# Ordering of the next block's tile-0 feature step against the expert-choice step on the Vector engine

A Trainium2 kernel in raw Bass, reviewed for correctness before it was run.

## The reference

~~~python
import numpy as np
import jax
import jax.numpy as jnp
def _softmax(x, axis=-1):
    return jax.nn.softmax(x, axis=axis)
def _gelu(x):
    return jax.nn.gelu(x, approximate=True)
def _silu(x):
    return jax.nn.silu(x)
def _sigmoid(x):
    return jax.nn.sigmoid(x)
def _layernorm(x, axis=-1, eps=1e-05):
    m = jnp.mean(x, axis=axis, keepdims=True)
    v = jnp.var(x, axis=axis, keepdims=True)
    return (x - m) / jnp.sqrt(v + eps)
def _scatter_add(tgt, idx, src, axis=0):
    return tgt.at[idx].add(src)
def _segment_sum(src, seg, n):
    return jax.ops.segment_sum(src, seg, n)
kernel_name = 'mk_seq_preln_d1_jaxref_r4_48b1ac'
def setup_inputs(seed: int=0):
    np.random.seed(seed)
    _w = jnp.asarray
    def _L0_attn_setup():
        import jax, jax.numpy as jnp
        import numpy as np
        B, N, D, H = (4, 1024, 256, 16)
        HD = D // H
        MLP = 4 * D
        def _ln(x, w, b):
            m = x.mean(-1, keepdims=True)
            v = x.var(-1, keepdims=True)
            return (x - m) / jnp.sqrt(v + 1e-05) * w + b
        key = jax.random.key(seed)
        ks = jax.random.split(key, 12)
        s = 1.0 / np.sqrt(D)
        sm = 1.0 / np.sqrt(MLP)
        return {'q_x': jax.random.normal(ks[0], (B, N, D), jnp.float32), 'ln1_w': jnp.ones((D,), jnp.float32), 'ln1_b': jnp.zeros((D,), jnp.float32), 'wq': jax.random.normal(ks[1], (D, D), jnp.float32) * s, 'bq': jnp.zeros((D,), jnp.float32), 'wk': jax.random.normal(ks[2], (D, D), jnp.float32) * s, 'bk': jnp.zeros((D,), jnp.float32), 'wv': jax.random.normal(ks[3], (D, D), jnp.float32) * s, 'bv': jnp.zeros((D,), jnp.float32), 'wo': jax.random.normal(ks[4], (D, D), jnp.float32) * s, 'bo': jnp.zeros((D,), jnp.float32), 'ln2_w': jnp.ones((D,), jnp.float32), 'ln2_b': jnp.zeros((D,), jnp.float32), 'fc_w': jax.random.normal(ks[5], (D, MLP), jnp.float32) * s, 'fc_b': jnp.zeros((MLP,), jnp.float32), 'proj_w': jax.random.normal(ks[6], (MLP, D), jnp.float32) * sm, 'proj_b': jnp.zeros((D,), jnp.float32)}
    _L0_attn_in = _L0_attn_setup()
    def _L0_ffn_setup():
        import jax, jax.numpy as jnp
        import numpy as np
        B, T, D = (4, 1024, 256)
        E = 8
        TOP_K = 2
        FFN = 768
        HALF = FFN // 2
        def _kaiming_uniform(key, shape, fan_in):
            bound = 1.0 / np.sqrt(fan_in)
            return jax.random.uniform(key, shape, jnp.float32, -bound, bound)
        key = jax.random.key(seed)
        ks = jax.random.split(key, 7)
        x = jax.random.normal(ks[0], (B, T, D), jnp.float32)
        gate_w = _kaiming_uniform(ks[1], (E, D), D) * 0.01
        w_up = _kaiming_uniform(ks[2], (E, FFN, D), D)
        w_down = _kaiming_uniform(ks[3], (E, D, HALF), HALF)
        sg_gate = _kaiming_uniform(ks[4], (HALF, D), D)
        sg_up = _kaiming_uniform(ks[5], (HALF, D), D)
        sg_down = _kaiming_uniform(ks[6], (D, HALF), HALF)
        return {'x': x, 'gate_w': gate_w, 'w_up': w_up, 'w_down': w_down, 'sg_gate': sg_gate, 'sg_up': sg_up, 'sg_down': sg_down}
    _L0_ffn_in = _L0_ffn_setup()
    _d = {'L0_attn_q_x': _L0_attn_in['q_x'], 'L0_attn_ln1_w': _L0_attn_in['ln1_w'], 'L0_attn_ln1_b': _L0_attn_in['ln1_b'], 'L0_attn_wq': _L0_attn_in['wq'], 'L0_attn_bq': _L0_attn_in['bq'], 'L0_attn_wk': _L0_attn_in['wk'], 'L0_attn_bk': _L0_attn_in['bk'], 'L0_attn_wv': _L0_attn_in['wv'], 'L0_attn_bv': _L0_attn_in['bv'], 'L0_attn_wo': _L0_attn_in['wo'], 'L0_attn_bo': _L0_attn_in['bo'], 'L0_attn_ln2_w': _L0_attn_in['ln2_w'], 'L0_attn_ln2_b': _L0_attn_in['ln2_b'], 'L0_attn_fc_w': _L0_attn_in['fc_w'], 'L0_attn_fc_b': _L0_attn_in['fc_b'], 'L0_attn_proj_w': _L0_attn_in['proj_w'], 'L0_attn_proj_b': _L0_attn_in['proj_b'], 'L0_ffn_gate_w': _L0_ffn_in['gate_w'], 'L0_ffn_w_up': _L0_ffn_in['w_up'], 'L0_ffn_w_down': _L0_ffn_in['w_down'], 'L0_ffn_sg_gate': _L0_ffn_in['sg_gate'], 'L0_ffn_sg_up': _L0_ffn_in['sg_up'], 'L0_ffn_sg_down': _L0_ffn_in['sg_down']}
    _x0 = _d['L0_attn_q_x']
    _d['L0_attn_q_x'] = jax.random.normal(jax.random.fold_in(jax.random.key(seed), 1), (16, 512, 256), dtype=_x0.dtype)
    del _x0
    return _d
def reference(L0_attn_q_x, L0_attn_ln1_w, L0_attn_ln1_b, L0_attn_wq, L0_attn_bq, L0_attn_wk, L0_attn_bk, L0_attn_wv, L0_attn_bv, L0_attn_wo, L0_attn_bo, L0_attn_ln2_w, L0_attn_ln2_b, L0_attn_fc_w, L0_attn_fc_b, L0_attn_proj_w, L0_attn_proj_b, L0_ffn_gate_w, L0_ffn_w_up, L0_ffn_w_down, L0_ffn_sg_gate, L0_ffn_sg_up, L0_ffn_sg_down):
    def _L0_attn_ref(q_x, ln1_w, ln1_b, wq, bq, wk, bk, wv, bv, wo, bo, ln2_w, ln2_b, fc_w, fc_b, proj_w, proj_b):
        import jax, jax.numpy as jnp
        import numpy as np
        B, N, D, H = (4, 1024, 256, 16)
        HD = D // H
        MLP = 4 * D
        def _ln(x, w, b):
            m = x.mean(-1, keepdims=True)
            v = x.var(-1, keepdims=True)
            return (x - m) / jnp.sqrt(v + 1e-05) * w + b
        b, n, c = q_x.shape
        xn = _ln(q_x, ln1_w, ln1_b)
        q = (xn @ wq + bq).reshape(b, n, H, HD).transpose(0, 2, 1, 3)
        k = (xn @ wk + bk).reshape(b, n, H, HD).transpose(0, 2, 1, 3)
        v = (xn @ wv + bv).reshape(b, n, H, HD).transpose(0, 2, 1, 3)
        fq = jax.nn.elu(q) + 1.0
        fk = jax.nn.elu(k) + 1.0
        kv = jnp.einsum('bhnd,bhne->bnde', fk, v)
        qkv = jnp.einsum('bhnd,bnde->bhne', fq, kv)
        k_sum = fk.sum(axis=1)
        qk = jnp.einsum('bhnd,bnd->bhn', fq, k_sum)
        attn = qkv / (qk[..., None] + 1e-06)
        attn = attn.transpose(0, 2, 1, 3).reshape(b, n, c)
        attn = attn @ wo + bo
        x = q_x + attn
        h = _ln(x, ln2_w, ln2_b)
        h = jax.nn.gelu(h @ fc_w + fc_b, approximate=False)
        return x + (h @ proj_w + proj_b)
    def _L0_ffn_ref(x, gate_w, w_up, w_down, sg_gate, sg_up, sg_down):
        import jax, jax.numpy as jnp
        import numpy as np
        B, T, D = (4, 1024, 256)
        E = 8
        TOP_K = 2
        FFN = 768
        HALF = FFN // 2
        def _kaiming_uniform(key, shape, fan_in):
            bound = 1.0 / np.sqrt(fan_in)
            return jax.random.uniform(key, shape, jnp.float32, -bound, bound)
        b, t, d = x.shape
        xf = x.reshape(b * t, d)
        N = xf.shape[0]
        logits = xf @ gate_w.T
        topk_logits, topk_idx = jax.lax.top_k(logits, TOP_K)
        topk_w = jax.nn.softmax(topk_logits.astype(jnp.float32), axis=-1).astype(x.dtype)
        comb = jnp.zeros((N, E), x.dtype).at[jnp.arange(N)[:, None], topk_idx].add(topk_w)
        wg = w_up[:, :HALF, :]
        wu = w_up[:, HALF:, :]
        out = jnp.zeros_like(xf)
        for e in range(E):
            g = xf @ wg[e].T
            u = xf @ wu[e].T
            y = jax.nn.silu(g) * u @ w_down[e].T
            out = out + comb[:, e:e + 1] * y
        shared = jax.nn.silu(xf @ sg_gate.T) * (xf @ sg_up.T) @ sg_down.T
        return (shared + out).reshape(b, t, d)
    x = L0_attn_q_x
    x = x + _L0_attn_ref(_layernorm(x, axis=-1), L0_attn_ln1_w, L0_attn_ln1_b, L0_attn_wq, L0_attn_bq, L0_attn_wk, L0_attn_bk, L0_attn_wv, L0_attn_bv, L0_attn_wo, L0_attn_bo, L0_attn_ln2_w, L0_attn_ln2_b, L0_attn_fc_w, L0_attn_fc_b, L0_attn_proj_w, L0_attn_proj_b)
    x = x + _L0_ffn_ref(_layernorm(x, axis=-1), L0_ffn_gate_w, L0_ffn_w_up, L0_ffn_w_down, L0_ffn_sg_gate, L0_ffn_sg_up, L0_ffn_sg_down)
    return x
_drawn_inputs = setup_inputs
def setup_inputs(seed=0):
    import zlib
    import numpy as np
    out = dict(_drawn_inputs(seed))
    spreads = {'L0_attn_ln1_w': (1.0, 0.2),
     'L0_attn_ln1_b': (0.0, 0.652),
     'L0_attn_bq': (0.0, 0.8),
     'L0_attn_bk': (0.0, 0.8),
     'L0_attn_bv': (0.0, 0.565),
     'L0_attn_bo': (0.0, 0.1),
     'L0_attn_ln2_w': (1.0, 0.2),
     'L0_attn_ln2_b': (0.0, 0.1),
     'L0_attn_fc_b': (0.0, 0.1),
     'L0_attn_proj_b': (0.0, 0.1)}
    factors = {'L0_attn_wq': 3.189}
    for name, (base, spread) in spreads.items():
        noise = np.random.default_rng([zlib.crc32(name.encode()), seed]).standard_normal(out[name].shape)
        drawn = base * np.exp(spread * noise) if base else spread * noise
        out[name] = jnp.asarray(drawn.astype(out[name].dtype))
    for name, factor in factors.items():
        out[name] = (out[name] * factor).astype(out[name].dtype)
    return out
~~~

## The kernel before

This version failed with a data race:

~~~text
RaceCondition: Single-core race (core 0)
WRITE(p_q0) without proper synchronization with prior op READ(p_q0) which is DVE instruction #158, but this WRITE is only synchronized with DVE instructions through #157.
Prior Instruction I-1945 : DVE TensorScalarPtr wait:S[qkv_taken]>=9 out=[dt.float32@fqk_pool_set:[[512, 128], [1, 512]]] in=[dt.float32@eqk0_set:[[512, 128], [1, 512]], 1, dt.float32@p_q0_set:[[512, 128], [1, 512]]] op0=AluOpType.min reverse0=False op1=AluOpType.max reverse1=False apply_transpose=False is_tensor_scalar_addr=False is_scalar_tensor_tensor=True is_tensor_tensor_scan=False negate_second_output=False  update:S[feat_ready]++1
Current Instruction I-1952 : DVE TensorReduce out=[dt.float32@p_q0_set+320:[[512, 128], [1, 4]]] in=[dt.float32@p_b1_set:[[512, 128], [8, 4], [1, 8]]] op=AluOpType.max axis=AxisListType.X negate=True  update:S[dve_done]++1
~~~

Parts that the change does not touch are left out, as marked.

~~~python
from contextlib import ExitStack
import concourse.bass as bass
from concourse import mybir
FP32 = mybir.dt.float32
BF16 = mybir.dt.bfloat16
INT32 = mybir.dt.int32
UINT32 = mybir.dt.uint32
ALU = mybir.AluOpType
ACT = mybir.ActivationFunctionType
AX = mybir.AxisListType
P = 128
TOKENS = 16 * 512
D = 256
KC = D // P
HEADS = 16
HD = D // HEADS
MLP = 4 * D
FCH = MLP // P
EXPERTS = 8
HALF = 384
HCH = HALF // P
TPB = 4
BLOCK = TPB * P
BLOCKS = TOKENS // BLOCK
EPS = 1e-5
REGION = TOKENS + P
SORTED_TILES = 2 * TOKENS // P + EXPERTS - 1
SPARE_TILES = EXPERTS
ROW = D + 4
C_TOK, C_W0, C_W1, C_E0 = D, D + 1, D + 2, D + 3
EXW = KC * 2 * HALF + HCH * D
POOL_TILE = 3
DVE_HEADS = 12
POOL_HEADS = HEADS - DVE_HEADS
ORDER = (POOL_TILE, 0, 1, 2)
POOL_STEPS, DVE_STEPS = 21, 77
HE = HD + 1
def build(nc, x, wqkv, b_tok, ln1w, ln1b, ln2w, ln2b, wo, fc_w, fc_b, proj_w, gate_w, sg_up, sg_down,
          experts, out):
    ctx = ExitStack()
    with ctx:
        def sb(name, shape, dt=FP32):
            return ctx.enter_context(nc.sbuf_tensor(name, shape, dt))
        def sem(name):
            return ctx.enter_context(nc.semaphore(name))
        x_blk = x.rearrange("(b t p) d -> b p t d", t=TPB, p=P)
        out_blk = out[0:TOKENS, :].rearrange("(b t p) d -> b p t d", t=TPB, p=P)
        rows_sorted = nc.dram_tensor("rows_sorted", [EXPERTS * REGION + SPARE_TILES * P, ROW], FP32,
# ... lines 49 to 138 left out
        def bank(name):
            return ctx.enter_context(nc.psum_tensor(name, [P, 512], FP32))
# ... lines 141 to 159 left out
        LOGITS, RANKS = 0, 2 * TPB * EXPERTS
# ... lines 161 to 176 left out
        qkv_taken = sem("qkv_taken")
        feat_ready = sem("feat_ready")
        pq_free = sem("pq_free")
        pool_v_used = sem("pool_v_used")
# ... lines 181 to 241 left out
        def wait(eng, s, value):
            if not isinstance(value, int) or value > 0:
                eng.wait_ge(s, value)
        def stand_alone(eng):
            eng.sem_inc(waits_passed, 1)
        class Chain:
# ... lines 248 to 269 left out
        FIRST, LAST = 3, BLOCKS
        block = ctx.enter_context(nc.Block())
        @block.sync
        def _(sp):
# ... lines 274 to 287 left out
            def body(c, core, stage_b, tail):
                if stage_b:
                    wait(sp, x1_read, c - 1)
                    sp.dma_start(xres[:], x_blk[bass.ds(c - 1, 1)].rearrange("b p t d -> p (b t) d")
                                 ).then_inc(xres_loaded, 16)
                if core and (not isinstance(c, int) or c < BLOCKS - 1):
                    wait(sp, xT_psum, 4 * (c + 1))
                    sp.dma_start(xin[:], x_blk[bass.ds(c + 1, 1)].rearrange("b p t d -> p (b t) d")
# ... lines 296 to 334 left out
        def _(pool):
# ... lines 336 to 374 left out
            def scatter(c):
                wait(pool, slots_ready, c - 1)
                stand_alone(pool)
                done(g.tensor_scalar(tok[:], tok[:], float(BLOCK), None, ALU.add))
                stand_alone(pool)
                done(g.tensor_copy(rows[:, :, C_TOK], tok[:]))
                stand_alone(pool)
                for s in range(2):
                    for t in range(TPB):
# ... lines 384 to 391 left out
            def body(c, core, stage_b, tail):
                if tail and (core or stage_b):
                    gate_shared(c)
                if core:
                    wait(pool, feat_ready, 4 * c + 1)
                    done(g.tensor_tensor(
                        prod_pool[:].rearrange("p (h d e) -> p h d e", h=HEADS, d=HD),
# ... lines 399 to 435 left out
            def add(k, j):
# ... lines 437 to 443 left out
                wait(pool, added[1 - j], before)
                stand_alone(pool)
                pool.indirect_dma_start(out=out[:, :],
                                        out_offset=bass.IndirectOffsetOnAxis(ap=tok_i[j], axis=0),
# ... lines 448 to 457 left out
        def _(act):
# ... lines 459 to 467 left out
            def take_qkv(c, u):
                n = 4 * c + u
                wait(act, qkv_psum, n + 1)
                wait(act, feat_ready, n - 1)
                a.activation(eqk[u % 2][:], p_qk[u % 2][:], ACT.Exp, bias=neg_1[:, 0:1])
                if u == 0:
# ... lines 474 to 498 left out
            def body(c, core, stage_b, tail):
                more = core and (not isinstance(c, int) or c < BLOCKS - 1)
                if core:
                    take_x(c, 2)
# ... lines 503 to 607 left out
        def _(dve):
# ... lines 609 to 614 left out
            def averages(mv):
                done.sync()
                stand_alone(dve)
                for t in range(TPB):
                    done.later(v.bn_aggr(mv[:, t, :], st6[:, t, :]))
                done.sync()
            def ln1_stats(b):
                wait(dve, xin_loaded, 16 * (b + 1))
                stats(lambda t: xin[:, t, :], mv_a)
                done.later(v.tensor_scalar(sq_a[:, 0, :], mv_a[:, :, 1], 1.0, EPS, ALU.mult, ALU.add))
                v.tensor_scalar(sq_a[:, 1, :], mv_a[:, :, 1], 1.0 + EPS, EPS * EPS,
                                              ALU.mult, ALU.add).then_inc(ln1_var, 1)
            def ln1_scales(b):
                wait(dve, ln1_std, b + 1)
                done(v.reciprocal(rs_a[:, 0:2], sq_a[:]))
                v.scalar_tensor_tensor(rs_a[:, 2:4], mv_a[:, :, 0].unsqueeze(1).to_broadcast([P, 2, TPB]), -1.0,
                                       rs_a[:, 0:2], ALU.mult, ALU.mult).then_inc(ln1_scale, 1)
            def scales_b(std, scale, c):
                wait(dve, std, c)
                done(v.reciprocal(rs_b[:, 0], sq_b[:]))
                v.scalar_tensor_tensor(rs_b[:, 1, :], mv_b[:, :, 0], -1.0, rs_b[:, 0, :],
                                                     ALU.mult, ALU.mult).then_inc(scale, 1)
            def keep_scales(c):
                wait(dve, a_ready, TPB * c)
                wait(dve, ln1_scale, c + 1)
                v.tensor_reduce(a_scale[:], rs_a[:, 0:4:2].unsqueeze(3), AX.X, ALU.add).then_inc(scale_ready, 1)
            def features(c, u):
                n = 4 * c + u
                wait(dve, qkv_taken, n + 1)
                out = fqk_pool if u == 0 else p_qk[u % 2]
                v.scalar_tensor_tensor(out[:], eqk[u % 2][:], 1.0, p_qk[u % 2][:], ALU.min, ALU.max
                                       ).then_inc(feat_ready, 1)
                if u > 0:
                    dve.wait_ge(feat_ready, n + 1)
                    done.later(v.tensor_copy(fq_pool[u % 2][:].rearrange("p h d -> p (h d)"),
                                             p_qk[u % 2][:, DVE_HEADS * HD:D]))
            def kv_products(u):
                fk = p_qk[u % 2][:, D:2 * D].rearrange("p (d h) -> p d h", d=HD)
                done.later(v.tensor_reduce(kvT[u % 2][:, HD, :], fk, AX.X, ALU.add))
                done.later(v.tensor_tensor(
                    prod[:, 0:HD * HD * HEADS].rearrange("p (e d h) -> p e d h", e=HD, d=HD),
                    fk.unsqueeze(1).to_broadcast([P, HD, HD, HEADS]),
                    v_dve[u % 2][:].unsqueeze(2).to_broadcast([P, HD, HD, HEADS]), ALU.mult))
            def kv_sum(u, half):
                e = HD // 2
                return v.tensor_reduce(
                    kvT[u % 2][:, half * e:(half + 1) * e, :].rearrange("p e d -> p (e d)"),
                    prod[:, half * e * HD * HEADS:(half + 1) * e * HD * HEADS]
                    .rearrange("p (a h) -> p a h", h=HEADS), AX.X, ALU.add)
            def kv_sums_1(u):
                done.sync()
                done.later(kv_sum(u, 0))
            def kv_sums_2(c, u):
                done.sync()
                announce(dve, kv_sum(u, 1), share_ready, 3 * c + u)
            def q_products(c, u, free):
                done.sync()
                n = DVE_HEADS
                ins = v.tensor_tensor(
                    prod[:, 0:n * HE * HD].rearrange("p (h e d) -> p h e d", h=n, e=HE),
                    p_qk[u % 2][:, 0:n * HD].rearrange("p (h d) -> p h d", h=n).unsqueeze(2)
                    .to_broadcast([P, n, HE, HD]),
                    kvT[u % 2][:].unsqueeze(1).to_broadcast([P, n, HE, HD]), ALU.mult)
                if free:
                    announce(dve, ins, pq_free, 4 * c + u + 1)
                else:
                    done.later(ins)
            def q_sums(u):
                done.sync()
                n = DVE_HEADS
                done.later(v.tensor_reduce(
                    qkv[u % 2][:, 0:n].rearrange("p h e -> p (h e)"),
                    prod[:, 0:n * HE * HD].rearrange("p (a d) -> p a d", d=HD), AX.X, ALU.add))
            def divide_1(src, at):
                return done.later(v.tensor_scalar(at, src[:, :, HD], 1e-6, None, ALU.add))
            def divide_2(first, at):
                done.reached(first)
                return done.later(v.reciprocal(at, at))
            def divide_3(second, t, src, at):
                done.reached(second)
                return v.tensor_tensor(attn[:, t, :].rearrange("p (h e) -> p h e", h=HEADS),
                                       src[:, :, 0:HD], at.unsqueeze(2).to_broadcast([P, HEADS, HD]),
                                       ALU.mult)
            def divide_and_sum(c, u):
                done.sync()
                src, at = qkv[(u - 1) % 2], den[u % 2][:, 0]
                wait(dve, share_done, 3 * c + u - 1)
                wait(dve, attnT_psum, KC * c)
                first = divide_1(src, at)
                kv_sums_1(u)
                second = divide_2(first, at)
                done.later(divide_3(second, u - 2, src, at))
                kv_sums_2(c, u)
            def residual_1(c):
                wait(dve, a_ready, TPB * c)
                wait(dve, wo_psum, c)
                flat = xmid[:].rearrange("p t d -> p (t d)")
                for k, bnk in enumerate((p_b2, p_b3)):
                    done.later(v.tensor_tensor(flat[:, 512 * k:512 * k + 512],
                                               flat[:, 512 * k:512 * k + 512], bnk[:], ALU.add))
                done.sync()
                stats(lambda t: xmid[:, t, :], mv_b)
                v.tensor_scalar(sq_b[:], mv_b[:, :, 1], 1.0, EPS, ALU.mult, ALU.add).then_inc(ln2_var, 1)
            def residual_2(c):
                wait(dve, xsum_ready, c)
                wait(dve, out_stored, 16 * (c - 1))
                flat, res = (z[:].rearrange("p t d -> p (t d)") for z in (x1, xres))
                for k, bnk in enumerate((p_b0, p_b1)):
                    wait(dve, proj_psum, 2 * (c - 1) + k + 1)
                    done(v.tensor_tensor(flat[:, 512 * k:512 * k + 512],
                                         res[:, 512 * k:512 * k + 512], bnk[:], ALU.add))
                    for t in range(TPB // 2 * k, TPB // 2 * (k + 1)):
                        done.later(v.bn_stats(st6[:, t, :], x1[:, t, :]))
                averages(mv_b)
                v.tensor_scalar(sq_b[:], mv_b[:, :, 1], 1.0, EPS, ALU.mult, ALU.add).then_inc(x1_read, 1)
            def choose(c):
                wait(dve, logits_psum, c)
                stand_alone(dve)
                logit = [p_b1[:, LOGITS + t * EXPERTS:LOGITS + (t + 1) * EXPERTS] for t in range(TPB)]
                for t in range(TPB):
                    done.later(v.max(top_v[:, t, :], logit[t]))
                done.later(v.tensor_reduce(neg_top, p_b1[:, LOGITS:LOGITS + TPB * EXPERTS]
                                           .rearrange("p (t e) -> p t e", t=TPB), AX.X, ALU.max, negate=True))
                done.sync()
                stand_alone(dve)
                for t in range(TPB):
                    done.later(v.max_index(top_i[:, t, :], top_v[:, t, :], logit[t]))
                v.tensor_tensor(gap[:], top_v[:, :, 1], neg_top, ALU.add).then_inc(gap_ready, 1)
                wait(dve, scattered, 16 * 2 * TPB * (c - 1))
                done.sync()
                done.later(v.tensor_copy(rows[:, :, C_E0], top_i[:, :, 0]))
                done(v.tensor_copy(first2, top_i[:, :, 0:2].rearrange("p t s -> p s t")))
                wide = [P, 2, TPB, EXPERTS]
                done(v.tensor_tensor(onehot[:], first2.unsqueeze(3).to_broadcast(wide),
                                     iota_e[:].unsqueeze(1).unsqueeze(1).to_broadcast(wide), ALU.is_equal))
                with nc.allow_low_precision(reason="zeros and ones"):
                    v.tensor_reduce(chosen[:].rearrange("p t e -> p (t e)"),
                                    onehot[:].rearrange("p s t e -> p (t e) s"), AX.X, ALU.add
                                    ).then_inc(chosen_ready, 1)
            def place(c):
                n = TPB * EXPERTS
                wait(dve, ranks_psum, c)
                done.later(v.tensor_tensor(
                    rank, p_b1[:, RANKS:RANKS + n].rearrange("p (t e) -> p t e", t=TPB),
                    free_row[:].unsqueeze(1).to_broadcast([P, TPB, EXPERTS]), ALU.add))
                done.sync()
                done.later(v.tensor_tensor(
                    slot_w[:].rearrange("p s t e -> p s (t e)"),
                    onehot[:].rearrange("p s t e -> p s (t e)"),
                    rank.rearrange("p t e -> p (t e)").unsqueeze(1).to_broadcast([P, 2, n]), ALU.mult))
                v.tensor_tensor(free_row[:], free_row[:], p_b1[:, RANKS + n:RANKS + n + EXPERTS],
                                              ALU.add).then_inc(ranks_read, 1)
                done.sync()
                with nc.allow_low_precision(reason="row numbers are whole and below 2^24"):
                    done.later(v.tensor_reduce(slot[:], slot_w[:].rearrange("p s t e -> p (s t) e"),
                                               AX.X, ALU.add))
            def weights(c):
                wait(dve, gap_exp, c)
                done(v.tensor_scalar(gap[:], gap_e[:], 1.0, None, ALU.add))
                done(v.reciprocal(rows[:, :, C_W0], gap[:]))
                v.tensor_tensor(rows[:, :, C_W1], gap_e[:], rows[:, :, C_W0], ALU.mult).then_inc(slots_ready, 1)
            def finish(c):
                wait(dve, down_psum, c - 1)
                flat = x1[:].rearrange("p t d -> p (t d)")
                done.later(v.tensor_tensor(flat[:, 0:512], flat[:, 0:512], p_b0[:], ALU.add))
                v.tensor_tensor(flat[:, 512:1024], flat[:, 512:1024], p_b1[:], ALU.add).then_inc(out_ready, 1)
            def body(c, core, stage_b, tail):
                last = isinstance(c, int) and c >= BLOCKS - 1
                if core:
                    features(c, 1)
                    kv_products(1)
                    kv_sums_1(1)
                if stage_b:
                    residual_1(c)
                if core:
                    keep_scales(c)
                if stage_b:
                    scales_b(ln2_std, ln2_scale, c)
                if core:
                    if not last:
                        ln1_stats(c + 1)
                    kv_sums_2(c, 1)
                    q_products(c, 1, last)
                    if not last:
                        ln1_scales(c + 1)
                        dve.wait_ge(ln1_scale, c + 2)
                        dve.sem_inc(pq_free, 1)
                    q_sums(1)
                    features(c, 2)
                    kv_products(2)
                if tail:
                    finish(c)
                if core:
                    divide_and_sum(c, 2)
                    q_products(c, 2, True)
                    q_sums(2)
                    features(c, 3)
                    kv_products(3)
                if stage_b:
                    residual_2(c)
                    scales_b(ln3_std, ln3_scale, c)
                if core:
                    divide_and_sum(c, 3)
                    q_products(c, 3, True)
                    if not last:
                        wait(dve, pool_q_used, c + 1)
                        features(c + 1, 0)
                if stage_b:
                    choose(c)
                if core:
                    q_sums(3)
                    wait(dve, attnT_psum, KC * c)
                    wait(dve, pool_qkv, c + 1)
                    wait(dve, share_done, 3 * c + 3)
                    if not last:
                        dve.wait_ge(feat_ready, 4 * c + 5)
                    done.sync()
                    rest = ((qkv_pool, den[0][:, 0], POOL_TILE), (qkv[1], den[0][:, 1], 2))
                    ones = [divide_1(src, at) for src, at, _ in rest]
                    twos = [divide_2(first, rest[i][1]) for i, first in enumerate(ones)]
                    thirds = [divide_3(twos[i], t, src, at) for i, (src, at, t) in enumerate(rest)]
                    done.later(thirds[0])
                    announce(dve, thirds[1], attn_ready, c + 1)
                    done.sync()
                if stage_b:
                    place(c)
                if core and not last:
                    done.sync()
                    dve.sem_inc(pq_free, 1)
                if stage_b:
                    weights(c)
            dve.wait_ge(pool_const, 4)
            ln1_stats(0)
            done(v.memset(neg_1[:], -1.0))
            announce(dve, v.memset(act_tmp[:], 0.0), tmp_ready, 1)
            ln1_scales(0)
            dve.wait_ge(weights_in[0], 16 * 7)
            dve.wait_ge(pool_const, 6)
            done(v.memset(bias_bf[:], 0.0))
            done(v.tensor_scalar(prod[:, 0:2 * D], prod[:, 0:2 * D], 1.0, None, ALU.add))
            for lo, hi in ((0, 3 * D), (3 * D, 5 * D)):
                left, part, high = prod[:, lo:hi], prod[:, 5 * D + lo:5 * D + hi], bias_hi[:, lo:hi]
                for row in (0, 32, 64):
                    ins = v.tensor_copy(bias_bf[row:row + 1, lo:hi], left[row:row + 1, :])
                    if row < 64:
                        done(ins)
                        done(v.tensor_copy(high, left))
                        done(v.tensor_copy(part, high))
                        done(v.tensor_tensor(left, left, part, ALU.subtract))
                if lo == 0:
                    announce(dve, ins, bias_ready, 1)
                else:
                    done(ins)
            done(v.tensor_copy(free_row[:], iota_r[:]))
            done(v.memset(pad_row[:, D:ROW], 0.0))
            done(v.tensor_scalar(pad_row[:, C_TOK:C_TOK + 1], iota_p[:], float(TOKENS), None, ALU.add))
            v.memset(pad_row[:, 0:D], 0.0).then_inc(const_ready, 1)
            features(0, 0)
            dve.wait_ge(feat_ready, 1)
            dve.sem_inc(pq_free, 1)
            for c in range(FIRST):
                body(c, True, c >= 1, c >= 2)
            with dve.Fori(FIRST, LAST - 1) as c:
                done.enter(c - FIRST, DVE_STEPS)
                body(c, True, True, True)
                done.leave(LAST - 1 - FIRST)
            body(BLOCKS - 1, True, True, True)
            body(BLOCKS, False, True, True)
            announce(dve, v.tensor_scalar(pad_at[:], free_row[:], iota_p[:, 0:1], None, ALU.add), pads_at, 1)
            done(v.tensor_tensor(tiles_f, free_row[:], iota_r[:], ALU.subtract))
            done(v.tensor_scalar(cnt_i, tiles_f, float(P - 1), None, ALU.add))
            done(v.tensor_scalar(cnt_i, cnt_i, P.bit_length() - 1, None, ALU.arith_shift_right))
            done(v.tensor_copy(tiles_f, cnt_i))
            done(v.tensor_copy(tiles_to, tiles_f))
            for e in range(1, EXPERTS):
                done(v.tensor_tensor(tiles_to[:, e:e + 1], tiles_to[:, e:e + 1], tiles_to[:, e - 1:e], ALU.add))
            over = prod[:, 0:SORTED_TILES * EXPERTS].rearrange("p (k e) -> p k e", e=EXPERTS)
            wide = [P, SORTED_TILES, EXPERTS]
            dve.wait_ge(pool_const, 8)
            done(v.tensor_tensor(over, iota_k.unsqueeze(2).to_broadcast(wide),
                                 tiles_to.unsqueeze(1).to_broadcast(wide), ALU.is_ge))
            done(v.tensor_reduce(tab_e, over, AX.X, ALU.add))
            done(v.tensor_scalar(tab_ei, tab_e, float(EXPERTS - 1), None, ALU.min))
            done(v.tensor_tensor(over, over, tiles_f.unsqueeze(1).to_broadcast(wide), ALU.mult))
            done(v.tensor_reduce(tab_first, over, AX.X, ALU.add))
            done(v.tensor_tensor(tab_first, iota_k, tab_first, ALU.subtract))
            done(v.tensor_scalar(tab_first, tab_first, float(P), None, ALU.mult))
            same = prod[:, SORTED_TILES * EXPERTS:SORTED_TILES * (EXPERTS + 1)]
            done(v.memset(same[:, 0:1], 0.0))
            done(v.tensor_tensor(same[:, 1:], tab_e[:, 1:], tab_e[:, :SORTED_TILES - 1], ALU.is_equal))
            done(v.scalar_tensor_tensor(same, tab_e, float(EXPERTS), same, ALU.is_lt, ALU.mult))
            done(v.scalar_tensor_tensor(tab_wait[:, 0:SORTED_TILES], same, -16.0, iota_w[:, 0:SORTED_TILES],
                                        ALU.mult, ALU.add))
            v.scalar_tensor_tensor(tab_row, tab_e, float(REGION), tab_first, ALU.mult, ALU.add
                                   ).then_inc(tables_ready, 1)
            wait(dve, up_taken, 2 * HCH * BLOCKS)
            announce(dve, v.tensor_tensor(sg_g, sg_g, sg_u, ALU.mult), shared_h, BLOCKS)
            body(BLOCKS + 1, False, False, True)
            def keep_meta(k, j):
                dve.wait_ge(xg_loaded[j], 16 * (k // 2 + 1) if isinstance(k, int) else 8 * (k - j) + 16)
                announce(dve, v.tensor_copy(meta, xg[j][:, D:ROW]), xg_meta, k + 1)
            def meta_weights(k, j):
                wait(dve, added[j], 16 * (k // 2) if isinstance(k, int) else 8 * (k - j))
                tok_c, w0, w1, e0 = (meta[:, i - D:i - D + 1] for i in (C_TOK, C_W0, C_W1, C_E0))
                done.later(v.tensor_copy(tok_i[j], tok_c))
                done(v.tensor_tensor(w_tmp[:, 0:1], e0, tab_e[:, bass.ds(k, 1)], ALU.is_equal))
                done(v.scalar_tensor_tensor(w_tmp[:, 1:2], w_tmp[:, 0:1], 0.0, w1, ALU.is_equal, ALU.mult))
                announce(dve, v.scalar_tensor_tensor(w_row[j], w0, w_tmp[:, 0:1], w_tmp[:, 1:2],
                                                     ALU.mult, ALU.add), w_ready, k + 1)
            def gated(k, j):
                dve.wait_ge(g_act, k + 1)
                dve.wait_ge(gu_psum, k + 1)
                wait(dve, hgT_psum, k)
                announce(dve, v.tensor_tensor(hg, hact, up_bank[j][:, 0:HALF], ALU.mult), hg_ready, k + 1)
            def take_hT(k, j):
                dve.wait_ge(hgT_psum, k + 1)
                wait(dve, y_psum, k - 1)
                announce(dve, v.tensor_copy(hgT[j], p_v[:, 0:HALF]), hgT_ready, k + 1)
            def tile(k, j):
                keep_meta(k, j)
                gated(k, j)
                take_hT(k, j)
                meta_weights(k, j)
            tile(0, 0)
            tile(1, 1)
            with dve.Fori(1, SORTED_TILES // 2) as m:
                done.enter(m - 1, 6)
                tile(2 * m, 0)
                tile(2 * m + 1, 1)
                done.leave(SORTED_TILES // 2 - 1)
            tile(SORTED_TILES - 1, 0)
        @block.tensor
        def _(pe):
            t_ = nc.tensor
            def project_x(c, u, part):
                n = 4 * c + u
                if part == "T":
                    wait(pe, xhat_ready, TPB * (c + 1))
                    wait(pe, xnT_ready, n)
                    for k in range(KC):
                        ins = t_.transpose(p_xT[:, k * P:(k + 1) * P],
                                           xin[:, ORDER[u], k * P:(k + 1) * P], ident[:])
                    ins.then_inc(xT_psum, 1)
                else:
                    wait(pe, xnT_ready, n + 1)
                    wait(pe, qkv_taken, n)
                    wait(pe, pq_free, n - 1)
                    parts = ((p_qk[u % 2], 0, 512), (p_v, 512, 768))
                    for bnk, lo, hi in parts:
                        for k in range(KC):
                            t_.matmul(bnk[:, 0:hi - lo], xnT[u % 2][:, k, :], wqkv_sb[:, k, lo:hi],
                                      start=k == 0, stop=False)
                    if isinstance(n, int) and n == 0:
                        pe.wait_ge(bias_ready, 1)
                    for bnk, lo, hi in parts:
                        ins = t_.matmul(bnk[:, 0:hi - lo], ones_bf[:], bias_bf[:, lo:hi],
                                        start=False, stop=True)
                    ins.then_inc(qkv_psum, 1)
            def transpose_block(src, banks, ready, tile_ready=None):
                for t in range(TPB):
                    if tile_ready:
                        tile_ready(t)
                    for k, bnk in enumerate(banks):
                        ins = t_.transpose(bnk[:, t * P:(t + 1) * P], src[:, t, k * P:(k + 1) * P], ident[:])
                        if t == TPB - 1:
                            ins.then_inc(ready, 1)
            def to_tokens(src, chunks, w, banks, bias_at, ready, at_last_chunk=None, between=None,
                          per_bank=False):
                for t in range(TPB):
                    o = banks[t // 2][:, (t % 2) * D:(t % 2 + 1) * D]
                    if t >= 2 and between:
                        between(t - 2)
                    for k in range(chunks):
                        if t == 0 and k == chunks - 1 and at_last_chunk:
                            at_last_chunk()
                        ins = t_.matmul(o, src[:, k, t * P:(t + 1) * P], w[:, k, :], start=k == 0,
                                        stop=bias_at is None and k == chunks - 1)
                    if bias_at is not None:
                        ins = t_.matmul(o, ones_bf[:], bias_bf[:, bias_at:bias_at + D], start=False, stop=True)
                    if t % 2 == 1 and (t == TPB - 1 or per_bank):
                        ins.then_inc(ready, 1)
            def body(c, core, stage_b, tail):
                more = core and (not isinstance(c, int) or c < BLOCKS - 1)
                if core:
                    project_x(c, 2, "T")
                if stage_b:
                    wait(pe, attn_ready, c)
                    wait(pe, ranks_read, c - 1)
                    wait(pe, up_taken, 2 * HCH * (c - 1) - 2)
                    transpose_block(attn, (p_b0, p_b1), attnT_psum)
                if core:
                    project_x(c, 3, "T")
                if stage_b:
                    if isinstance(c, int) and c == 1:
                        pe.wait_ge(const_ready, 1)
                        pe.wait_ge(weights_in[1], 16 * 3)
                        pe.wait_ge(weights_in[2], 16 * 3)
                    wait(pe, up_taken, 2 * HCH * (c - 1))
                    wait(pe, attnT_ready, KC * (c - 1) + 1)
                    to_tokens(bT, KC, wo_sb, (p_b2, p_b3), 3 * D, wo_psum,
                              at_last_chunk=lambda: wait(pe, attnT_ready, KC * c))
                if core:
                    project_x(c, 2, "P")
                if tail:
                    wait(pe, shared_h, c - 1)
                    if not stage_b:
                        wait(pe, ranks_read, c - 1)
                    to_tokens(sg_g, HCH, sgdn_sb, (p_b0, p_b1), None, down_psum)
                if stage_b:
                    transpose_block(hnorm, (p_b2, p_b3), hT_psum,
                                    lambda t: wait(pe, h_ready, TPB * (c - 1) + t + 1))
                if core and not stage_b:
                    project_x(c, 3, "P")
                if stage_b:
                    wait(pe, hT_ready, KC * (c - 1) + 1)
                    for f in range(FCH):
# ... lines 1031 to 1154 left out
def kernel(**inputs):
# ... lines 1156 to 1189 left out
    for name, a in arrays.items():
        feeds[f"in_{name}"] = np.ascontiguousarray(a)
        args.append(nc.dram_tensor(f"in_{name}", list(a.shape), mybir.dt.from_np(a.dtype),
                                   kind="ExternalInput").ap())
    args.append(nc.dram_tensor("out_rows", [TOKENS + P, D], FP32, kind="ExternalOutput").ap())
# ... lines 1195 to 1198 left out
~~~

## The change

The Vector engine reads the query/key bank `p_q0` in `features(c + 1, 0)`, and the routing step `choose(c)` then uses part of that bank as scratch for `neg_top`. The change moves the wait on `feat_ready` from the divide group to directly behind the feature step. It closes that wait with a stand-alone semaphore instruction, so nothing in `choose` starts before the read of `p_q0` has finished.

~~~diff
--- before.py
+++ after.py
@@ -818,17 +818,17 @@
                     q_products(c, 3, True)
                     if not last:
                         wait(dve, pool_q_used, c + 1)
                         features(c + 1, 0)
+                        dve.wait_ge(feat_ready, 4 * c + 5)
+                        stand_alone(dve)
                 if stage_b:
                     choose(c)
                 if core:
                     q_sums(3)
                     wait(dve, attnT_psum, KC * c)
                     wait(dve, pool_qkv, c + 1)
                     wait(dve, share_done, 3 * c + 3)
-                    if not last:
-                        dve.wait_ge(feat_ready, 4 * c + 5)
                     done.sync()
                     rest = ((qkv_pool, den[0][:, 0], POOL_TILE), (qkv[1], den[0][:, 1], 2))
                     ones = [divide_1(src, at) for src, at, _ in rest]
                     twos = [divide_2(first, rest[i][1]) for i, first in enumerate(ones)]
~~~

## The check

The check is the build for the chip, then a run in the instruction-level simulator with its race detector on. The run must end, and the outputs must be finite and agree with the reference within bounds. The ways it can end:

A. it passes
B. a data race: two accesses to the same memory (SBUF, PSUM or DRAM) that nothing orders, a PSUM bank conflict among them
C. a semaphore race: a wait that different increments can meet, or an increment or clear that is not ordered with a wait and can change what the wait sees
D. deadlock or hang: instructions wait on each other for ever, whether the build finds the cycle, the simulator stops, or the run times out
E. NaN or inf turns up in an output or on the way
F. wrong values: finite, but they differ from the reference by more than the check allows
G. a read of memory that was never written or still holds another tile's data, or an access out of bounds
H. the build refuses the kernel: no space, an operand or instruction that the hardware rules do not allow, or a check of the builder such as low-precision accumulation
I. the chip stops the program with an error

## The review, before the run

**The reported pair.** The read is `v.scalar_tensor_tensor(out[:], eqk[u % 2][:], 1.0, p_qk[u % 2][:], ...)` in `features(c + 1, 0)`. It is Vector instruction #158 and waits `qkv_taken >= 9`, so 4(c+1)+1 = 9 and c = 1. The write is the `neg_top` reduction in `choose(1)`, into `p_q0+320`. For u = 0, `features` skips its own wait, since that sits under `if u > 0`. The detector therefore knew Vector instructions only through #157.

**Does the new wait name the right increment?** `feat_ready` rises once per `features` call, in the order n = 4c+u. `features(c + 1, 0)` has n = 4c+4 and leaves the count at 4c+5. The wait is `dve.wait_ge(feat_ready, 4 * c + 5)`, which is 9 at c = 1. Only that instruction can bring the count there, and all increments come from one in-order engine. The order now covers #158.

**Does the wait bind before the write?** `stand_alone(dve)` gives the wait its own `sem_inc(waits_passed, 1)`. `choose` then adds `wait(dve, logits_psum, c)` and another `stand_alone`. The four `v.max` calls and the reduction follow in the stream.

**What the old position protected.** The old wait stood ahead of the divides and of the last `pq_free` increment. The new one is earlier in the same stream under the same `not last` condition, so both remain covered. The `done.sync()` that collects `q_sums(3)` is still there.

**Other parties on `p_q0`.** The matmul write for n = 4c+4 and ScalarE's `Exp` read come before `qkv_taken`, which `features` waits for. The next matmul into the bank is n = 4c+6 and waits `pq_free >= 4c+5`. Counting `pq_free`:
- 1 before the loop
- 4c+2 after tile 1
- 4c+3 after tile 2
- 4c+4 after tile 3
- 4c+5 after `place`, behind `done.sync()`

The bank cannot be overwritten while `neg_top` or any other scratch there is live. The `gap` instruction that reads `neg_top` signals only `gap_ready`. Later `done` instructions on the same engine cover it, since the detector counts a prefix of the engine's instructions.

**Last blocks.** At c = BLOCKS-1, `last` skips both the feature step and the wait. `p_q0` was last read by `q_products(c, 2, True)`, ahead of several syncs. At c = BLOCKS, `core` is False and no projection is pending.

**Deadlock.** The engine waits for its own earlier instruction. That instruction's wait on `qkv_taken` already blocked everything behind it, so no new cycle can form. `place(c)` needs `ranks_psum`, which follows `chosen_ready`, and nothing there needs `pq_free` at 4c+5.

**Step counts.** `stand_alone` raises `waits_passed`, not `dve_done`, so `DVE_STEPS = 77` and `done.enter`/`done.leave` still agree. No wait on `waits_passed` appears in the lines shown. The register form of the wait was already used in this loop.

**Rest of routing.**
- The Vector engine rewrites its columns of `rows` only after `wait(dve, scattered, 16 * 2 * TPB * (c - 1))`, which is 8 scatters per block.
- The logits in `p_b1` are read before `chosen_ready` lets the rank matmul write.
- `free_row` is read, synced and then updated; `done` calls in `weights` cover the update.
- `gap` combines `top_v` with the PSUM scratch `neg_top`. The build already accepted it.

**Numerics.** Arithmetic is unchanged. With p = q+1, `max(min(exp(p-1), 1), p)` equals elu(q)+1. The weights 1/(1+e) and e/(1+e) match the two-way softmax.

**Least trust.** The earlier run stopped in `choose(1)`. The rest of `choose`, `place`, the scatter and the expert phase were not reached by it, and some of that code is not shown. `p_q0`, which is both a matmul bank and routing scratch, is the place where a second unordered access would most likely appear. The lines available close it.

Chances: A 72%, B 12%, C 3%, D 5%, E 1%, F 4%, G 1%, H 1.5%, I 0.5%.

Forecast: A

## The result

The version passed the check. It also gave the right result on a Trainium2 chip.

## Why

**The pair from the earlier run.** The read is the `scalar_tensor_tensor` of `features(c + 1, 0)`. The tool message gives its wait as `S[qkv_taken]>=9`. The code waits for n + 1 with n = 4(c + 1), so n = 8 and c = 1. The write is the negated `neg_top` reduction in `choose(1)`, into `p_q0_set+320`. With u = 0, `features` skips its own wait, which sits under `if u > 0`. The write was therefore synchronized only through #157, one instruction short of the read, #158.

**What now orders it.** `dve.wait_ge(feat_ready, 4 * c + 5)` stands directly behind `features(c + 1, 0)` and ahead of `choose(c)`. `feat_ready` rises once per `features` call on the Vector engine, so call n leaves it at n + 1. For n = 4c + 4 that is 4c + 5, which is 9 at c = 1. `stand_alone(dve)` follows the wait with a semaphore instruction, so the wait is not left to combine with the `logits_psum` wait that opens `choose`. Whether the wait alone would have been enough is not run.

The diff holds nothing else, and the version passes, so the change, the moved wait together with `stand_alone(dve)`, removed the reported race.

**What the old position covered.** The old wait stood after `choose(c)` and before the divides. The new one is earlier in the same engine's stream under the same `if not last`. The divides and the closing `dve.sem_inc(pq_free, 1)` therefore still come after it.

**The next matmul into `p_q0`.** After `features(c + 1, 0)`, that is n = 4c + 6, which waits for `pq_free >= 4c + 5`. The count is 1 before the loop, then 4c + 2, 4c + 3 and 4c + 4 after tiles 1, 2 and 3. It reaches 4c + 5 only late in the body, after `place(c)` where that runs and behind `done.sync()`. By then `choose` has finished with `neg_top`.

**No new cycle.** The wait is for an earlier instruction of the same engine. That instruction already waits on `qkv_taken`, and everything behind it on the engine was already held by that.

**Small slips, by count; none of them was run.**
- With `4 * c + 4`, `features(c, 3)` already satisfies the wait, and the same race returns.
- With `4 * c + 6`, the wait asks for `features(c + 1, 1)`, which comes later in the same stream. The engine would wait for itself.
- Without `if not last`, c = 15 would wait for 65. There are 16 blocks of 4 calls, so the count ends at 64 and the engine would hang.

**The last core block.** At c = 15 there is no `features(c + 1, 0)`. The last read of `p_q0` before `choose` is `q_products(c, 2, True)`, with several `done.sync()` calls between.

**Not settled.** The earlier run shows nothing beyond the point where it stopped, so the later phases rest on the pass itself. Whether the old order would have given wrong numbers on the chip is not run.

## On a chip

A race-clean simulator pass does not by itself show that the chip's engines overlap accesses as the simulator models them; the Trainium skill ("VectorE: DVE Perf Modes") says that program order on the Vector engine alone does not make a read after a write safe, and it gives no measurement for a write after a read like this one. Here the Trainium2 run gave the right result, which covers this version only and says nothing about the order before the change.

## The review in hindsight

The forecast was right. The deciding step was to check the value as well as the place: "`features(c + 1, 0)` has n = 4c+4 and leaves the count at 4c+5", met by one in-order engine, with the wait ahead of the write. Showing that the old position's duties "remain covered" closed the usual risk of moving a wait, and the `pq_free` count closed the next overwrite of the bank.

The review was also right to say that the earlier run had not reached the code behind `choose(1)`. It put 12% on a data race of any kind, and the run reported none. No real flaw stands out.

## What to carry to other kernels

When a bank serves as an operand and later as scratch on the same engine, look for a semaphore wait between the last read and the first scratch write, because program order alone did not satisfy the race detector here. When a wait is moved earlier, count which increment meets it. Where the waiting engine itself makes that increment, check that the instruction stands ahead of the new place in its stream, and check that everything the old place protected is still behind the wait. Keep the condition of the instruction that increments, so that the last trip does not wait for a count that never comes.
